# A change to a kernel

A Trainium2 kernel in Tile for eight cores. Each change is traced through the code before it is run; then its result is given, and at the end why.

## The inputs

From the reference program:

~~~python
kernel_name = 'mk_adj_resnorm_d2_adj_r2_957858'
~~~

The reference program's inputs, by name, type and shape, before any split over the cores:

~~~text
x: bfloat16 [16, 512, 512]
adj: bfloat16 [16, 512, 512]
L0_gnn_router_w: bfloat16 [512, 4]
L0_gnn_router_b: bfloat16 [4]
L0_gnn_expert_w: bfloat16 [4, 512, 512]
L0_gnn_bn_gamma: bfloat16 [4, 512]
L0_gnn_bn_beta: bfloat16 [4, 512]
L1_gnn_Wq: bfloat16 [512, 512]
L1_gnn_Wk: bfloat16 [512, 512]
L1_gnn_Wv: bfloat16 [512, 512]
L1_gnn_Wo: bfloat16 [512, 512]
~~~

## The kernel

This version passes the check below.

~~~python
import contextlib
from collections import deque
import numpy as np
import concourse.bass as bass
from concourse import mybir
from concourse.kernels.custom_comms.operand import get_peer_info
from concourse.libnrt import ArmIdentity
F32 = mybir.dt.float32
BF16 = mybir.dt.bfloat16
I32 = mybir.dt.int32
AF = mybir.ActivationFunctionType
ALU = mybir.AluOpType
AX = mybir.AxisListType
PE = mybir.EngineType.PE
POOL = mybir.EngineType.Pool
ACT = mybir.EngineType.Activation
DVE = mybir.EngineType.DVE
SP = mybir.EngineType.SP
NB = 2
N = 512
D = 512
T = 4
NE = 4
NH = 16
HD = 32
BN_EPS = 1e-5
LN_EPS = 1e-5
GROUPS = [list(range(8))]
def input_shard_spec():
    return {
        "x": (("core_a", "core_b", "hbm"), None, None),
        "adj": (("core_a", "core_b", "hbm"), None, None),
    }
def kernel(tc, ins, outs):
    nc = tc.nc
    x, adj, out = ins["x"], ins["adj"], outs[0]
    pid = nc.sync.partition_id()
    ident_np = np.eye(128, dtype=np.float32)
    sel_np = np.zeros((128, 16), np.float32)
    for p in range(128):
        sel_np[p, p % 8] = 1.0
    sel_np[0:8, 8] = 1.0
    sel_np[8:16, 9] = 1.0
    sel_np[:, 10:14] = np.arange(4)[None, :]
    ident_d = nc.inline_tensor(ident_np, "ident_f32")
    sel_d = nc.inline_tensor(sel_np, "sel_f32")
    pa_of = {}
    for k in range(128):
        a = ArmIdentity(k, n=128)
        pa_of[a.logical] = a.pa
    with contextlib.ExitStack() as st:
        cp = st.enter_context(tc.sbuf_pool(name="const", bufs=1))
        wp = st.enter_context(tc.sbuf_pool(name="work", bufs=1))
        pp = st.enter_context(tc.sbuf_pool(name="probs", bufs=2))
        sp = st.enter_context(tc.sbuf_pool(name="small", bufs=2))
        ps = st.enter_context(tc.psum_pool(name="ps", bufs=5))
        po = st.enter_context(tc.psum_pool(name="po", bufs=2))
        pf = st.enter_context(tc.psum_pool(name="pf", bufs=1))
        def bank(dt=F32):
            return ps.tile([128, 512 if dt == F32 else 1024], dt, name="s", tag="s")
        def olbank(dt=F32):
            return po.tile([128, 512 if dt == F32 else 1024], dt, name="ol", tag="ol")
        def fbank():
            return pf.tile([128, 512], F32, name="f", tag="f")
        st.enter_context(tc.manual_schedule(engines={PE, ACT, DVE, SP}))
        nc.scalar.preload_act_table_set("natural_log_exp_and_others")
        xn = [wp.tile([128, T, D], BF16, name=f"xn{b}", tag=f"A{b}") for b in range(NB)]
        an = [wp.tile([128, T, N], BF16, name=f"an{b}", tag=f"B{b}") for b in range(NB)]
        identf = cp.tile([128, 128], F32, name="identf")
        self32 = cp.tile([128, 16], F32, name="self32")
        rwb = cp.tile([128, T, NE], BF16, name="rwb")
        rbb = cp.tile([128, NE], BF16, name="rbb")
        gb = cp.tile([32, 128], BF16, name="gb")
        wraw = {}
        nc.scalar.dma_start(out=identf[:], in_=ident_d[:, :])
        for b in range(NB):
            xv = x[b].rearrange("(t p) d -> p t d", p=128)
            av_ = adj[b].rearrange("(t p) m -> p t m", p=128)
            if b == 0:
                for i in range(2):
                    nc.sync.dma_start(out=xn[b][:, 2 * i : 2 * i + 2, :], in_=xv[:, 2 * i : 2 * i + 2, :])
                for i in range(2):
                    nc.sync.dma_start(out=an[b][:, 2 * i : 2 * i + 2, :], in_=av_[:, 2 * i : 2 * i + 2, :])
            else:
                nc.sync.dma_start(out=xn[b][:], in_=xv)
                nc.sync.dma_start(out=an[b][:], in_=av_)
        nc.scalar.dma_start(out=rwb[:], in_=ins["L0_gnn_router_w"][:, :].rearrange("(t p) e -> p t e", p=128))
        nc.scalar.dma_start(out=rbb[:], in_=ins["L0_gnn_router_b"][:].partition_broadcast(128))
        nc.gpsimd.dma_start(out=self32[:], in_=sel_d[:, :])
        nc.gpsimd.dma_start(out=gb[0:16, :], in_=ins["L0_gnn_bn_gamma"][:, :].rearrange("e (t k) -> (e t) k", k=128))
        nc.gpsimd.dma_start(out=gb[16:32, :], in_=ins["L0_gnn_bn_beta"][:, :].rearrange("e (t k) -> (e t) k", k=128))
        warm = cp.tile([128, 512], BF16, name="warm")
        nc.vector.memset(warm[:], 0.0)
        def warm_pe(n):
            w = olbank()
            for _ in range(n):
                nc.tensor.matmul(w[:], lhsT=warm[:, 0:128], rhs=warm[:], start=True, stop=True)
        warm_pe(9)
        ones_f = cp.tile([128, 128], F32, name="ones_f")
        nc.vector.memset(ones_f[:], 1.0)
        ones32 = cp.tile([128, 32], BF16, name="ones32")
        nc.vector.memset(ones32[:], 1.0)
        eps = cp.tile([128, 1], F32, name="eps")
        nc.vector.memset(eps[:], LN_EPS)
        identb = cp.tile([128, 128], BF16, name="identb")
        nc.vector.tensor_copy(identb[:], identf[:])
        rwf = cp.tile([128, T, NE], F32, name="rwf")
        nc.vector.tensor_copy(rwf[:], rwb[:])
        def rsqrt_eps(dst, src):
            nc.scalar.activation(dst, src, AF.Ln, bias=eps[:])
            nc.scalar.activation(dst, dst, AF.Exp, scale=-0.5)
        xT = [wp.tile([128, T, N], BF16, name=f"xT{b}", tag=f"X{b}") for b in range(NB)]
        aT = [wp.tile([128, T, N], BF16, name=f"aT{b}", tag=f"D{b}") for b in range(NB)]
        eT = [wp.tile([128, T, N], BF16, name=f"eT{b}") for b in range(NB)]
        oT = [wp.tile([128, T, N], F32, name=f"oT{b}", tag=f"Z{b}") for b in range(NB)]
        tT = [wp.tile([128, T, N], BF16, name=f"tT{b}", tag=f"F{b}") for b in range(NB)]
        wsel = [wp.tile([128, T, D], BF16, name=f"wsel{b}", tag=f"C{b}") for b in range(NB)]
        ST = cp.tile([128, NB, T, 2], F32, name="ST")
        xs = cp.tile([128, NB, T], F32, name="xs")
        sc = cp.tile([1, NB, NE], F32, name="sc")
        oh1 = cp.tile([1, NB, NE], F32, name="oh1")
        oh = cp.tile([128, NB, NE], F32, name="oh")
        idx = cp.tile([1, NB], I32, name="idx")
        iota = self32[:, 10:14]
        def transpose4(src, outs_, t_outer):
            order = [(t, h) for t in range(T) for h in range(T)] if t_outer else [(t, h) for h in range(T) for t in range(T)]
            for t, h in order:
                nc.tensor.transpose(
                    outs_[h][:, t * 128 : (t + 1) * 128], src[:, t, h * 128 : (h + 1) * 128], identb[:]
                )
        def x_transpose(b):
            tps = [bank(BF16) for _ in range(T)]
            transpose4(xn[b], tps, b == 0)
            for h in range(T):
                nc.scalar.activation(xT[b][:, h, :], tps[h][:, 0:512], AF.Copy, accum_out=xs[:, b, h : h + 1])
        def adj_transpose(b):
            tps = [bank(BF16), olbank(BF16), olbank(BF16), bank(BF16)]
            transpose4(an[b], tps, b == 0)
            for m in range(T):
                nc.vector.tensor_copy(aT[b][:, m, :], tps[m][:, 0:512])
        def route(b):
            spm = fbank()
            for h in range(T):
                nc.tensor.matmul(
                    spm[0:1, 0:NE], lhsT=xs[:, b, h : h + 1], rhs=rwf[:, h, :], start=h == 0, stop=h == T - 1,
                )
            nc.vector.scalar_tensor_tensor(
                sc[:, b, :], spm[0:1, 0:NE], 1.0 / N, rbb[0:1, :], op0=ALU.mult, op1=ALU.add
            )
            mx = sp.tile([1, 1], F32, name="mx")
            nc.vector.tensor_reduce(mx[:], sc[:, b, :], axis=AX.X, op=ALU.max)
            pen = sp.tile([1, NE], F32, name="pen")
            nc.vector.tensor_scalar(pen[:], sc[:, b, :], mx[:], 4.0, op0=ALU.is_lt, op1=ALU.mult)
            nc.vector.tensor_tensor(pen[:], pen[:], iota[0:1, :], op=ALU.add)
            mi = sp.tile([1, 1], F32, name="mi")
            nc.vector.tensor_reduce(mi[:], pen[:], axis=AX.X, op=ALU.min)
            nc.vector.tensor_scalar_min(mi[:], mi[:], 3.0)
            nc.vector.tensor_copy(idx[:, b : b + 1], mi[:])
            nc.vector.tensor_scalar(oh1[:, b, :], iota[0:1, :], mi[:], None, op0=ALU.is_equal)
            ev = nc.sync.value_load(idx[0:1, b : b + 1], min_val=0, max_val=NE - 1)
            nc.sync.dma_start(
                out=wsel[b][:],
                in_=ins["L0_gnn_expert_w"][bass.ds(ev, 1), :, :].rearrange("e (t p) k -> p (e t) k", p=128),
            )
        def agg(b, extra_dve=None):
            for h in range(T):
                tps = bank()
                for m in range(T):
                    nc.tensor.matmul(
                        tps[:], lhsT=xn[b][:, m, h * 128 : (h + 1) * 128], rhs=aT[b][:, m, :],
                        start=m == 0, stop=m == T - 1,
                    )
                nc.vector.tensor_copy(tT[b][:, h, :], tps[:])
                if extra_dve:
                    extra_dve(h)
        def expert(b, extra_act=None, extra_dve=None):
            for k in range(T):
                ops = bank()
                for h in range(T):
                    nc.tensor.matmul(
                        ops[:], lhsT=wsel[b][:, h, k * 128 : (k + 1) * 128], rhs=tT[b][:, h, :],
                        start=h == 0, stop=h == T - 1,
                    )
                nc.scalar.activation(oT[b][:, k, :], ops[:], AF.Copy)
                bs = sp.tile([128, 6], F32, name="bs")
                nc.vector.bn_stats(bs[:], oT[b][:, k, :])
                nc.vector.bn_aggr(ST[:, b, k, :], bs[:])
                if extra_act:
                    extra_act(k)
                if extra_dve:
                    extra_dve(k)
        rsw = {w: cp.tile([128, T], F32, name=f"rs{w}") for w in ("Wq", "Wk", "Wv")}
        def row_mean(w, t):
            junk = sp.tile([128, D], BF16, name="junk")
            nc.scalar.activation(junk[:], wraw[w][:, t, :], AF.Copy, scale=1.0 / D, accum_out=rsw[w][:, t : t + 1])
        def center(w, t):
            nc.vector.tensor_scalar(wraw[w][:, t, :], wraw[w][:, t, :], rsw[w][:, t : t + 1], None, op0=ALU.subtract)
        def load_w(w):
            wraw[w] = wp.tile([128, T, D], BF16, name=f"raw{w}", tag=f"R{w}")
            nc.sync.dma_start(out=wraw[w][:], in_=ins[f"L1_gnn_{w}"][:, :].rearrange("(t p) h -> p t h", p=128))
        x_transpose(0)
        adj_transpose(0)
        route(0)
        agg(0)
        load_w("Wq")
        x_transpose(1)
        adj_transpose(1)
        route(1)
        for w in ("Wk", "Wv", "Wo"):
            load_w(w)
        ohp = fbank()
        nc.tensor.matmul(
            ohp[:, 0 : NB * NE], lhsT=ones_f[0:1, :], rhs=oh1[:].rearrange("p b e -> p (b e)"), start=True, stop=True
        )
        nc.vector.tensor_copy(oh[:].rearrange("p b e -> p (b e)"), ohp[:, 0 : NB * NE])
        ohs = cp.tile([16, NE], F32, name="ohs")
        nc.vector.tensor_scalar(ohs[:], oh[0:16, 0, :], self32[0:16, 8:9], None, op0=ALU.mult)
        nc.vector.scalar_tensor_tensor(ohs[:], oh[0:16, 1, :], self32[0:16, 9:10], ohs[:], op0=ALU.mult, op1=ALU.add)
        oha = cp.tile([128, NE], F32, name="oha")
        with tc.collective(replica_groups=GROUPS, shared_outs=[oha[:]], sems=1) as cc:
            (recv,) = cc.sems
            inc = cc.remote_dma_broadcast_einops(oha[:], ohs[:], remote_sem=recv, repeat="R p f -> S (R p) f")
            cc.wait_inc(recv, inc, acquire=[oha[:]])
        expert(0, extra_act=lambda k: row_mean("Wq", k))
        for t in range(T):
            row_mean("Wk", t)
        nc.scalar.activation(eT[0][:], aT[0][:], AF.Exp, scale=2.0)
        agg(1, extra_dve=lambda h: center("Wq", h))
        expert(1, extra_act=lambda k: row_mean("Wv", k), extra_dve=lambda k: center("Wk", k))
        sq = cp.tile([128, NB, T], F32, name="sq")
        nc.vector.tensor_tensor(sq[:], ST[:, :, :, 0], ST[:, :, :, 0], op=ALU.mult)
        nc.vector.tensor_tensor(ST[:, :, :, 1], ST[:, :, :, 1], sq[:], op=ALU.add)
        sps = fbank()
        nc.tensor.transpose(sps[0:16, 0:128], ST[:].rearrange("p b t s -> p (b t s)"), identf[:])
        stm = cp.tile([16, 128], F32, name="stm")
        nc.vector.tensor_copy(stm[:], sps[0:16, 0:128])
        sta = cp.tile([128, 128], F32, name="sta")
        with tc.collective(replica_groups=GROUPS, shared_outs=[sta[:]], sems=1) as cc:
            (recv,) = cc.sems
            inc = cc.remote_dma_broadcast_einops(sta[:], stm[:], remote_sem=recv, repeat="R p f -> S (R p) f")
            cc.wait_inc(recv, inc, acquire=[sta[:]])
        wT = {w: wp.tile([128, T, D], BF16, name=f"wT{w}") for w in ("Wq", "Wk", "Wv", "Wo")}
        def transpose_w(w):
            for h in range(T):
                tp = bank(BF16)
                for t in range(T):
                    nc.tensor.transpose(tp[:, t * 128 : (t + 1) * 128], wraw[w][:, t, h * 128 : (h + 1) * 128], identb[:])
                if h % 2:
                    nc.scalar.activation(wT[w][:, h, :], tp[:, 0:512], AF.Copy)
                else:
                    nc.vector.tensor_copy(wT[w][:, h, :], tp[:, 0:512])
        transpose_w("Wk")
        match = cp.tile([128, NB], F32, name="match")
        mtmp = cp.tile([128, NB, NE], F32, name="mtmp")
        nc.vector.tensor_tensor(
            mtmp[:], oh[:], oha[:].unsqueeze(1).to_broadcast([128, NB, NE]), op=ALU.mult
        )
        nc.vector.tensor_reduce(match[:], mtmp[:], axis=AX.X, op=ALU.add)
        cps = olbank()
        nc.tensor.matmul(cps[:, 0:NB], lhsT=ones_f[:], rhs=match[:], start=True, stop=True)
        gps = olbank(BF16)
        nc.tensor.transpose(gps[:, 0:32], gb[:], identb[0:32, 0:32])
        transpose_w("Wq")
        cnt = cp.tile([128, NB], F32, name="cnt")
        rcnt = cp.tile([128, NB], F32, name="rcnt")
        nc.vector.tensor_scalar(cnt[:], cps[:, 0:NB], 0.125, 1.0 / N, op0=ALU.mult, op1=ALU.max)
        nc.vector.reciprocal(rcnt[:], cnt[:])
        nc.vector.tensor_tensor(match[:], match[:], rcnt[:], op=ALU.mult)
        selm = cp.tile([128, NB, 8], F32, name="selm")
        nc.vector.tensor_tensor(
            selm[:], match[:].unsqueeze(2).to_broadcast([128, NB, 8]),
            self32[:, 0:8].unsqueeze(1).to_broadcast([128, NB, 8]), op=ALU.mult,
        )
        gbT = cp.tile([128, 2, NE, T], F32, name="gbT")
        nc.vector.tensor_copy(gbT[:], gps[:, 0:32].rearrange("p (a e t) -> p a e t", a=2, e=NE))
        gsel = cp.tile([128, 2, NB, T], F32, name="gsel")
        for b in range(NB):
            gtmp = sp.tile([128, 2, T, NE], F32, name="gtmp")
            nc.vector.tensor_tensor(
                gtmp[:],
                gbT[:].rearrange("p a e t -> p a t e"),
                oh[:, b, :].unsqueeze(1).unsqueeze(1).to_broadcast([128, 2, T, NE]),
                op=ALU.mult,
            )
            nc.vector.tensor_reduce(gsel[:, :, b, :], gtmp[:], axis=AX.X, op=ALU.add)
        nc.scalar.activation(eT[1][:], aT[1][:], AF.Exp, scale=2.0)
        pst = fbank()
        nc.tensor.matmul(pst[:, 0:16], lhsT=sta[:], rhs=selm[:].rearrange("p b c -> p (b c)"), start=True, stop=True)
        mv = pst[:, 0:16].rearrange("p (b t s) -> p b t s", b=NB, s=2)
        m2 = cp.tile([128, NB, T], F32, name="m2")
        mean = cp.tile([128, NB, T], F32, name="mean")
        nc.vector.tensor_copy(mean[:], mv[:, :, :, 0])
        nc.vector.tensor_tensor(m2[:], mean[:], mean[:], op=ALU.mult)
        nc.vector.tensor_tensor(m2[:], mv[:, :, :, 1], m2[:], op=ALU.subtract)
        av = cp.tile([128, NB, T], F32, name="av")
        bv = cp.tile([128, NB, T], F32, name="bv")
        rsqrt_eps(av[:], m2[:])
        nc.vector.tensor_tensor(av[:], av[:], gsel[:, 0], op=ALU.mult)
        nc.vector.tensor_tensor(bv[:], mean[:], av[:], op=ALU.mult)
        nc.vector.tensor_tensor(bv[:], gsel[:, 1], bv[:], op=ALU.subtract)
        for t in range(T):
            center("Wv", t)
        transpose_w("Wv")
        transpose_w("Wo")
        G = [[wp.tile([128, 7, 2, D], BF16, name=f"G{b}{h}") for h in range(2)] for b in range(NB)]
        ob = [wp.tile([128, T, D], BF16, name=f"ob{b}", tag=["RWv", "RWo"][b]) for b in range(NB)]
        oTn = [wp.tile([128, T, N], BF16, name=f"oTn{b}", tag=["RWq", "RWk"][b]) for b in range(NB)]
        zT = [wp.tile([128, T, N], BF16, name=f"zT{b}", tag=f"F{b}") for b in range(NB)]
        zs = [wp.tile([128, T, N], BF16, name=f"zs{b}", tag=f"C{b}") for b in range(NB)]
        qT = [wp.tile([128, T, N], BF16, name=f"qT{b}", tag=f"A{b}") for b in range(NB)]
        kT = [wp.tile([128, T, N], BF16, name=f"kT{b}", tag=f"B{b}") for b in range(NB)]
        V = [wp.tile([128, T, D], BF16, name=f"V{b}", tag=f"D{b}") for b in range(NB)]
        rstd = [cp.tile([128, T], F32, name=f"rstd{b}") for b in range(NB)]
        rbc = [wp.tile([128, N], F32, name=f"rbc{b}") for b in range(NB)]
        zq = {}
        ys = {}
        def y_tile(b, k):
            y = ys[b, k] = sp.tile([128, N], BF16, name="y", bufs=4)
            nc.scalar.activation(y[:], oT[b][:, k, :], AF.Relu, scale=av[:, b, k : k + 1], bias=bv[:, b, k : k + 1])
        def z_tile(b, k, eng):
            if k == 0:
                zq[b] = wp.tile([128, T, N], BF16, name=f"zq{b}", tag="zq")
            nc.vector.tensor_tensor(zT[b][:, k, :], ys.pop((b, k))[:], xT[b][:, k, :], op=ALU.add)
            eng.tensor_tensor(zq[b][:, k, :], zT[b][:, k, :], zT[b][:, k, :], op=ALU.mult)
        def stats_mm(b, f, ks=range(T)):
            for k in ks:
                for t in range(T):
                    for i, src in enumerate((zT[b], zq[b])):
                        nc.tensor.matmul(
                            f[:, 2 * t + i : 2 * t + i + 1], lhsT=src[:, k, t * 128 : (t + 1) * 128],
                            rhs=ones32[:, 0:1], start=k == 0 and t == 0 and i == 0,
                            stop=k == T - 1 and t == T - 1 and i == 1,
                        )
        mzs, vzs = {}, {}
        def stats_dve(b, f):
            mz = mzs[b] = cp.tile([128, T, 2], F32, name=f"mz{b}")
            nc.vector.tensor_scalar(mz[:].rearrange("p t i -> p (t i)"), f[:, 0 : 2 * T], 1.0 / D, None, op0=ALU.mult)
            vz = vzs[b] = cp.tile([128, T], F32, name=f"vz{b}")
            nc.vector.tensor_tensor(vz[:], mz[:, :, 0], mz[:, :, 0], op=ALU.mult)
            nc.vector.tensor_tensor(vz[:], mz[:, :, 1], vz[:], op=ALU.subtract)
        def stats_act(b):
            rsqrt_eps(rstd[b][:], vzs[b][:])
        def bcast_mm(b, f):
            for t in range(T):
                nc.tensor.matmul(
                    f[:, t * 128 : (t + 1) * 128], lhsT=rstd[b][:, t : t + 1].to_broadcast([128, 128]), rhs=identf[:],
                    start=True, stop=True,
                )
        def bcast_post(b, f):
            nc.vector.tensor_copy(rbc[b][:], f[:])
        def zscale(b):
            for k in range(T):
                nc.gpsimd.tensor_tensor(zs[b][:, k, :], zT[b][:, k, :], rbc[b][:], op=ALU.mult)
        def qk_mm(b, d, w, f):
            for h in range(T):
                nc.tensor.matmul(
                    f[:], lhsT=wT[w][:, h, d * 128 : (d + 1) * 128], rhs=zT[b][:, h, :], start=h == 0, stop=h == T - 1
                )
        def qk_post(b, d, w, f):
            dst = qT if w == "Wq" else kT
            nc.vector.tensor_tensor(dst[b][:, d, :], f[:], rbc[b][:], op=ALU.mult)
        def v_mm(b, t, f):
            for h in range(T):
                nc.tensor.matmul(
                    f[:], lhsT=zT[b][:, h, t * 128 : (t + 1) * 128], rhs=wT["Wv"][:, h, :], start=h == 0, stop=h == T - 1
                )
        def v_post(b, t, f):
            nc.vector.tensor_scalar(V[b][:, t, :], f[:], rstd[b][:, t : t + 1], None, op0=ALU.mult)
        def wo_mm(b, t, f, ds=range(T), first=True, last=True):
            for d in ds:
                nc.tensor.matmul(
                    f[:], lhsT=oTn[b][:, d, t * 128 : (t + 1) * 128], rhs=wT["Wo"][:, d, :],
                    start=first and d == ds[0], stop=False if not last else d == ds[-1],
                )
        def res_mm(b, t, f):
            for k in range(T):
                nc.tensor.matmul(
                    f[:, k * 128 : (k + 1) * 128], lhsT=zs[b][:, k, t * 128 : (t + 1) * 128], rhs=identb[:],
                    start=k == 0, stop=False,
                )
        lnv = {}
        def ln_copy(b, t, f):
            z2 = lnv[b, t] = sp.tile([128, D], F32, name="z2"), sp.tile([128, 3], F32, name="mvt")
            nc.vector.tensor_copy(z2[0][:], f[:])
        def ln_stats(b, t, src=None):
            z2, mvt = lnv[b, t]
            bs = sp.tile([128, 6], F32, name="lbs")
            nc.vector.bn_stats(bs[:], z2[:])
            nc.vector.bn_aggr(mvt[:, 0:2], bs[:])
        def ln_act(b, t):
            mvt = lnv[b, t][1]
            rsqrt_eps(mvt[:, 2:3], mvt[:, 1:2])
        def ln_out(b, t):
            z2, mvt = lnv.pop((b, t))
            nc.vector.tensor_scalar(
                ob[b][:, t, :], z2[:], mvt[:, 0:1], mvt[:, 2:3], op0=ALU.subtract, op1=ALU.mult
            )
        outv = out[:, :, :].rearrange("(r b) (t p) c -> b p r t c", b=NB, p=128)
        def send(b, half, cc):
            recv = cc.sems[2 * b + half]
            g = G[b][half]
            t0 = 2 * half
            for arm in tc.SwitchCoreId([POOL], n=128):
                r = arm.logical % 8
                base = arm.logical - r
                root = pa_of[base]
                if r == 0:
                    total = 0
                    for s in range(1, 8):
                        total += get_peer_info(pa_of[base + s], root).peer_dma_mask.bit_count()
                    cc.wait_entry_barrier(synchronizes=[g[:]])
                    cc.wait_inc(recv, total, acquire=[g[:]])
                else:
                    info = get_peer_info(arm.pa, root)
                    cc.remote_dma(
                        g[:, r - 1].rearrange("p t c -> p (t c)"),
                        ob[b][:, t0 : t0 + 2, :].rearrange("p t c -> p (t c)"),
                        remote_sem=recv, pid=info.peer_pid, routing_id=info.peer_routing_id,
                        dma_engine_mask=info.peer_dma_mask,
                    )
            nc.sync.dma_start(out=outv[b, :, 0, t0 : t0 + 2], in_=ob[b][:, t0 : t0 + 2, :], cond=pid == 0)
            for r in range(1, 8):
                nc.sync.dma_start(out=outv[b, :, r, t0 : t0 + 2], in_=g[:, r - 1], cond=pid == 0)
        units = deque()
        early, dve_jobs, act_jobs = {}, {}, {}
        def unit(mm, dve):
            units.append((mm, dve))
        def run_pe(g):
            if units:
                mm, dve = units.popleft()
                f = fbank()
                mm(f)
                early.setdefault(g + 1, []).append(lambda: dve(f, g + 1))
        def run(jobs, g):
            for fn in jobs.pop(g, []):
                fn()
        def qk_unit(b, d, w):
            unit(lambda f: qk_mm(b, d, w, f), lambda f, g: qk_post(b, d, w, f))
        def v_unit(b, t):
            unit(lambda f: v_mm(b, t, f), lambda f, g: v_post(b, t, f))
        def wo_unit(b, t, cc):
            def mm(f):
                res_mm(b, t, f)
                wo_mm(b, t, f, first=False)
            def post(f, g):
                ln_copy(b, t, f)
                dve_jobs.setdefault(g, []).append(lambda: ln_stats(b, t))
                act_jobs.setdefault(g + 1, []).append(lambda: ln_act(b, t))
                def finish():
                    ln_out(b, t)
                    if t % 2:
                        send(b, t // 2, cc)
                dve_jobs.setdefault(g + 1, []).append(finish)
            unit(mm, post)
        groups = [(b, half, q, mp) for b in range(NB) for half in range(2) for q in range(T) for mp in range(2)]
        p2s, ols = {}, {}
        def scores(g):
            b, half, q, mp = groups[g]
            n0 = half * 256
            tiles = [bank() for _ in range(4)]
            for mi in range(2):
                m = 2 * mp + mi
                for j in range(4):
                    nc.tensor.matmul(
                        tiles[j][:, mi * 256 : mi * 256 + 256],
                        lhsT=kT[b][32 * j : 32 * j + 32, q, m * 128 : (m + 1) * 128],
                        rhs=qT[b][32 * j : 32 * j + 32, q, n0 : n0 + 256],
                        start=True, stop=True,
                    )
            p = pp.tile([128, 4, 2, 256], BF16, name="p", bufs=2)
            p2 = pp.tile([128, 4, 2, 256], BF16, name="p2", bufs=3)
            run(early, g)
            for j in range(4):
                nc.scalar.activation(
                    p[:, j], tiles[j][:].rearrange("p (a n) -> p a n", a=2), AF.Exp, scale=float(D) ** -0.5
                )
                if j % 2:
                    nc.vector.tensor_tensor(
                        p2[:, j - 1 : j + 1], p[:, j - 1 : j + 1],
                        eT[b][:, 2 * mp : 2 * mp + 2, n0 : n0 + 256].unsqueeze(1).to_broadcast([128, 2, 2, 256]),
                        op=ALU.mult,
                    )
            p2s[g] = p2
        def pv(g):
            b, half, q, mp = groups[g]
            if mp == 0:
                ols[g] = olbank()
            ol = ols[g - mp]
            p2 = p2s.pop(g)
            for mi in range(2):
                m = 2 * mp + mi
                for j in range(4):
                    h = 4 * q + j
                    nc.tensor.matmul(
                        ol[32 * j : 32 * j + 32, 0:256], lhsT=V[b][:, m, h * 32 : h * 32 + 32], rhs=p2[:, j, mi, :],
                        start=m == 0, stop=False,
                    )
                for j in range(4):
                    nc.tensor.matmul(
                        ol[32 * j : 32 * j + 32, 256:512], lhsT=ones32[:], rhs=p2[:, j, mi, :],
                        start=False, stop=m == T - 1,
                    )
        def normalize(g):
            b, half, q, mp = groups[g]
            if mp == 1:
                ol = ols.pop(g - 1)
                lr = sp.tile([128, 256], F32, name="lr")
                nc.scalar.activation(lr[:], ol[:, 256:512], AF.Ln)
                nc.scalar.activation(lr[:], lr[:], AF.Exp, scale=-1.0)
                nc.vector.tensor_tensor(
                    oTn[b][:, q, half * 256 : half * 256 + 256], ol[:, 0:256], lr[:], op=ALU.mult
                )
        with tc.collective(
            replica_groups=GROUPS, shared_outs=[G[b][h][:] for b in range(NB) for h in range(2)], sems=4,
            alternate_barrier_sems=True,
        ) as cc:
            fk, fq, fk1, f = olbank(), olbank(), bank(), fbank()
            for k in range(T):
                y_tile(0, k)
                z_tile(0, k, nc.vector)
                for w, d, dst in (("Wk", 0, fk), ("Wq", 0, fq), ("Wk", 1, fk1)):
                    nc.tensor.matmul(
                        dst[:], lhsT=wT[w][:, k, d * 128 : d * 128 + 128], rhs=zT[0][:, k, :], start=k == 0, stop=k == T - 1
                    )
                stats_mm(0, f, [k])
            y_tile(1, 0)
            y_tile(1, 1)
            stats_dve(0, f)
            stats_act(0)
            fv0 = bank()
            v_mm(0, 0, fv0)
            fb = bank()
            bcast_mm(0, fb)
            nc.scalar.activation(rbc[0][:], fb[:], AF.Copy)
            fv1 = fbank()
            v_mm(0, 1, fv1)
            qk_post(0, 0, "Wk", fk)
            qk_post(0, 0, "Wq", fq)
            qk_post(0, 1, "Wk", fk1)
            for t, fv in ((0, fv0), (1, fv1)):
                nc.scalar.activation(V[0][:, t, :], fv[:], AF.Copy, scale=rstd[0][:, t : t + 1])
            late_v = {}
            def v_late():
                for t in (2, 3):
                    late_v[t] = olbank()
                    v_mm(0, t, late_v[t])
                early.setdefault(1, []).extend([lambda t=t: v_post(0, t, late_v[t]) for t in (2, 3)])
            qk_unit(0, 1, "Wq")
            for d in (2, 3):
                qk_unit(0, d, "Wk")
                qk_unit(0, d, "Wq")
            def stats_post(f, g):
                stats_dve(1, f)
                act_jobs.setdefault(g, []).append(lambda: stats_act(1))
            unit(lambda f: stats_mm(1, f), stats_post)
            v_unit(1, 0)
            unit(lambda f: bcast_mm(1, f), lambda f, g: bcast_post(1, f))
            v_unit(1, 1)
            v_unit(1, 2)
            wo_unit(0, 0, cc)
            wo_unit(0, 1, cc)
            for d in (0, 1):
                qk_unit(1, d, "Wk")
                qk_unit(1, d, "Wq")
            v_unit(1, 3)
            for d in (2, 3):
                qk_unit(1, d, "Wk")
                qk_unit(1, d, "Wq")
            wo_unit(0, 2, cc)
            wo_unit(0, 3, cc)
            last = len(groups) - 1
            dve_jobs[0] = [lambda: z_tile(1, 0, nc.gpsimd)]
            dve_jobs[1] = [lambda: z_tile(1, 1, nc.gpsimd), lambda: y_tile(1, 2)]
            dve_jobs[2] = [lambda: z_tile(1, 2, nc.gpsimd), lambda: y_tile(1, 3)]
            dve_jobs[3] = [lambda: z_tile(1, 3, nc.gpsimd)]
            dve_jobs.setdefault(4, []).append(lambda: zscale(0))
            dve_jobs.setdefault(15, []).append(lambda: zscale(1))
            for g in range(last + 1):
                if g == 26:
                    wo_unit(1, 0, cc)
                    wo_unit(1, 1, cc)
                scores(g)
                run(act_jobs, g)
                if g == 0:
                    v_late()
                if g >= 2:
                    pv(g - 2)
                run_pe(g)
                run(dve_jobs, g)
                if g >= 2:
                    normalize(g - 2)
            pv(last - 1)
            assert not units and not early
            tails = {}
            for t in (2, 3):
                tails[t] = bank()
                res_mm(1, t, tails[t])
                wo_mm(1, t, tails[t], ds=range(0, 3), first=False, last=False)
            pv(last)
            normalize(last)
            for t in (2, 3):
                wo_mm(1, t, tails[t], ds=range(3, 4), first=False)
                lnv[1, t] = tails[t], sp.tile([128, 3], F32, name="mvt")
                ln_stats(1, t)
            for t in (2, 3):
                ln_act(1, t)
            for t in (2, 3):
                ln_out(1, t)
            send(1, 1, cc)
~~~

## The check

Each version is built for the chip and then run in the instruction-level simulator with its race detector on. The run must end, and the outputs must be finite and agree with the reference within bounds. A version can fail by a data race, a semaphore race, a deadlock, NaN or inf, wrong values, a read of memory that it has not written, or a refusal by the build. The simulator fills memory that was never written with NaN and refuses most reads of bytes that still belong to an earlier tile. Tile gives a tile its slot at its first write; tiles of one tag take their slots in the order in which the code first writes them, while other ready work may be reordered; a deadlock over slots is found when the kernel is built.

## Change 1, to the kernel above

~~~diff
--- before.py
+++ after.py
@@ -72,6 +72,9 @@
         rbb = cp.tile([128, NE], BF16, name="rbb")
         gb = cp.tile([32, 128], BF16, name="gb")
         wraw = {}
+        def load_w(w):
+            wraw[w] = wp.tile([128, T, D], BF16, name=f"raw{w}", tag=f"R{w}")
+            nc.sync.dma_start(out=wraw[w][:], in_=ins[f"L1_gnn_{w}"][:, :].rearrange("(t p) h -> p t h", p=128))
         nc.scalar.dma_start(out=identf[:], in_=ident_d[:, :])
         for b in range(NB):
             xv = x[b].rearrange("(t p) d -> p t d", p=128)
@@ -84,6 +87,8 @@
             else:
                 nc.sync.dma_start(out=xn[b][:], in_=xv)
                 nc.sync.dma_start(out=an[b][:], in_=av_)
+        for w in ("Wq", "Wk"):
+            load_w(w)
         nc.scalar.dma_start(out=rwb[:], in_=ins["L0_gnn_router_w"][:, :].rearrange("(t p) e -> p t e", p=128))
         nc.scalar.dma_start(out=rbb[:], in_=ins["L0_gnn_router_b"][:].partition_broadcast(128))
         nc.gpsimd.dma_start(out=self32[:], in_=sel_d[:, :])
@@ -183,7 +188,7 @@
                     )
                 nc.scalar.activation(oT[b][:, k, :], ops[:], AF.Copy)
                 bs = sp.tile([128, 6], F32, name="bs")
-                nc.vector.bn_stats(bs[:], oT[b][:, k, :])
+                nc.vector.bn_stats(bs[:], ops[:])
                 nc.vector.bn_aggr(ST[:, b, k, :], bs[:])
                 if extra_act:
                     extra_act(k)
@@ -195,18 +200,16 @@
             nc.scalar.activation(junk[:], wraw[w][:, t, :], AF.Copy, scale=1.0 / D, accum_out=rsw[w][:, t : t + 1])
         def center(w, t):
             nc.vector.tensor_scalar(wraw[w][:, t, :], wraw[w][:, t, :], rsw[w][:, t : t + 1], None, op0=ALU.subtract)
-        def load_w(w):
-            wraw[w] = wp.tile([128, T, D], BF16, name=f"raw{w}", tag=f"R{w}")
-            nc.sync.dma_start(out=wraw[w][:], in_=ins[f"L1_gnn_{w}"][:, :].rearrange("(t p) h -> p t h", p=128))
         x_transpose(0)
         adj_transpose(0)
         route(0)
+        for t in range(T):
+            row_mean("Wq", t)
         agg(0)
-        load_w("Wq")
         x_transpose(1)
         adj_transpose(1)
         route(1)
-        for w in ("Wk", "Wv", "Wo"):
+        for w in ("Wv", "Wo"):
             load_w(w)
         ohp = fbank()
         nc.tensor.matmul(
@@ -221,12 +224,36 @@
             (recv,) = cc.sems
             inc = cc.remote_dma_broadcast_einops(oha[:], ohs[:], remote_sem=recv, repeat="R p f -> S (R p) f")
             cc.wait_inc(recv, inc, acquire=[oha[:]])
-        expert(0, extra_act=lambda k: row_mean("Wq", k))
+        expert(0, extra_act=lambda k: row_mean("Wk", k))
         for t in range(T):
-            row_mean("Wk", t)
-        nc.scalar.activation(eT[0][:], aT[0][:], AF.Exp, scale=2.0)
+            row_mean("Wv", t)
+        nc.scalar.activation(eT[0][:, 0:2], aT[0][:, 0:2], AF.Exp, scale=2.0)
         agg(1, extra_dve=lambda h: center("Wq", h))
-        expert(1, extra_act=lambda k: row_mean("Wv", k), extra_dve=lambda k: center("Wk", k))
+        match = cp.tile([128, NB], F32, name="match")
+        mtmp = cp.tile([128, NB, NE], F32, name="mtmp")
+        nc.vector.tensor_tensor(
+            mtmp[:], oh[:], oha[:].unsqueeze(1).to_broadcast([128, NB, NE]), op=ALU.mult
+        )
+        nc.vector.tensor_reduce(match[:], mtmp[:], axis=AX.X, op=ALU.add)
+        expert(1, extra_dve=lambda k: center("Wk", k) if k < 3 else None)
+        wT = {w: wp.tile([128, T, D], BF16, name=f"wT{w}") for w in ("Wq", "Wk", "Wv", "Wo")}
+        def transpose_w(w, act=(1, 3), tiles=range(T)):
+            for h in tiles:
+                tp = bank(BF16)
+                for t in range(T):
+                    nc.tensor.transpose(tp[:, t * 128 : (t + 1) * 128], wraw[w][:, t, h * 128 : (h + 1) * 128], identb[:])
+                if h in act:
+                    nc.scalar.activation(wT[w][:, h, :], tp[:, 0:512], AF.Copy)
+                else:
+                    nc.vector.tensor_copy(wT[w][:, h, :], tp[:, 0:512])
+        transpose_w("Wo", act=range(T))
+        cps = olbank()
+        nc.tensor.matmul(cps[:, 0:NB], lhsT=ones_f[:], rhs=match[:], start=True, stop=True)
+        gps = olbank(BF16)
+        nc.tensor.transpose(gps[:, 0:32], gb[:], identb[0:32, 0:32])
+        transpose_w("Wq", act=(0, 1), tiles=range(2))
+        nc.scalar.activation(eT[0][:, 2:4], aT[0][:, 2:4], AF.Exp, scale=2.0)
+        nc.scalar.activation(eT[1][:, 2:4], aT[1][:, 2:4], AF.Exp, scale=2.0)
         sq = cp.tile([128, NB, T], F32, name="sq")
         nc.vector.tensor_tensor(sq[:], ST[:, :, :, 0], ST[:, :, :, 0], op=ALU.mult)
         nc.vector.tensor_tensor(ST[:, :, :, 1], ST[:, :, :, 1], sq[:], op=ALU.add)
@@ -239,28 +266,6 @@
             (recv,) = cc.sems
             inc = cc.remote_dma_broadcast_einops(sta[:], stm[:], remote_sem=recv, repeat="R p f -> S (R p) f")
             cc.wait_inc(recv, inc, acquire=[sta[:]])
-        wT = {w: wp.tile([128, T, D], BF16, name=f"wT{w}") for w in ("Wq", "Wk", "Wv", "Wo")}
-        def transpose_w(w):
-            for h in range(T):
-                tp = bank(BF16)
-                for t in range(T):
-                    nc.tensor.transpose(tp[:, t * 128 : (t + 1) * 128], wraw[w][:, t, h * 128 : (h + 1) * 128], identb[:])
-                if h % 2:
-                    nc.scalar.activation(wT[w][:, h, :], tp[:, 0:512], AF.Copy)
-                else:
-                    nc.vector.tensor_copy(wT[w][:, h, :], tp[:, 0:512])
-        transpose_w("Wk")
-        match = cp.tile([128, NB], F32, name="match")
-        mtmp = cp.tile([128, NB, NE], F32, name="mtmp")
-        nc.vector.tensor_tensor(
-            mtmp[:], oh[:], oha[:].unsqueeze(1).to_broadcast([128, NB, NE]), op=ALU.mult
-        )
-        nc.vector.tensor_reduce(match[:], mtmp[:], axis=AX.X, op=ALU.add)
-        cps = olbank()
-        nc.tensor.matmul(cps[:, 0:NB], lhsT=ones_f[:], rhs=match[:], start=True, stop=True)
-        gps = olbank(BF16)
-        nc.tensor.transpose(gps[:, 0:32], gb[:], identb[0:32, 0:32])
-        transpose_w("Wq")
         cnt = cp.tile([128, NB], F32, name="cnt")
         rcnt = cp.tile([128, NB], F32, name="rcnt")
         nc.vector.tensor_scalar(cnt[:], cps[:, 0:NB], 0.125, 1.0 / N, op0=ALU.mult, op1=ALU.max)
@@ -283,7 +288,13 @@
                 op=ALU.mult,
             )
             nc.vector.tensor_reduce(gsel[:, :, b, :], gtmp[:], axis=AX.X, op=ALU.add)
-        nc.scalar.activation(eT[1][:], aT[1][:], AF.Exp, scale=2.0)
+        center("Wk", 3)
+        for t in range(T):
+            center("Wv", t)
+        transpose_w("Wq", tiles=(2, 3))
+        transpose_w("Wk")
+        transpose_w("Wv")
+        warm_pe(2)
         pst = fbank()
         nc.tensor.matmul(pst[:, 0:16], lhsT=sta[:], rhs=selm[:].rearrange("p b c -> p (b c)"), start=True, stop=True)
         mv = pst[:, 0:16].rearrange("p (b t s) -> p b t s", b=NB, s=2)
@@ -298,11 +309,9 @@
         nc.vector.tensor_tensor(av[:], av[:], gsel[:, 0], op=ALU.mult)
         nc.vector.tensor_tensor(bv[:], mean[:], av[:], op=ALU.mult)
         nc.vector.tensor_tensor(bv[:], gsel[:, 1], bv[:], op=ALU.subtract)
-        for t in range(T):
-            center("Wv", t)
-        transpose_w("Wv")
-        transpose_w("Wo")
-        G = [[wp.tile([128, 7, 2, D], BF16, name=f"G{b}{h}") for h in range(2)] for b in range(NB)]
+        warm_pe(7)
+        chunks = [(0, 0, 2), (0, 2, 2), (1, 0, 2), (1, 2, 1), (1, 3, 1)]
+        G = [wp.tile([128, 7, nt, D], BF16, name=f"G{i}") for i, (_, _, nt) in enumerate(chunks)]
         ob = [wp.tile([128, T, D], BF16, name=f"ob{b}", tag=["RWv", "RWo"][b]) for b in range(NB)]
         oTn = [wp.tile([128, T, N], BF16, name=f"oTn{b}", tag=["RWq", "RWk"][b]) for b in range(NB)]
         zT = [wp.tile([128, T, N], BF16, name=f"zT{b}", tag=f"F{b}") for b in range(NB)]
@@ -342,9 +351,8 @@
             rsqrt_eps(rstd[b][:], vzs[b][:])
         def bcast_mm(b, f):
             for t in range(T):
-                nc.tensor.matmul(
-                    f[:, t * 128 : (t + 1) * 128], lhsT=rstd[b][:, t : t + 1].to_broadcast([128, 128]), rhs=identf[:],
-                    start=True, stop=True,
+                nc.tensor.transpose(
+                    f[:, t * 128 : (t + 1) * 128], rstd[b][:, t : t + 1].to_broadcast([128, 128]), identf[:]
                 )
         def bcast_post(b, f):
             nc.vector.tensor_copy(rbc[b][:], f[:])
@@ -396,10 +404,10 @@
                 ob[b][:, t, :], z2[:], mvt[:, 0:1], mvt[:, 2:3], op0=ALU.subtract, op1=ALU.mult
             )
         outv = out[:, :, :].rearrange("(r b) (t p) c -> b p r t c", b=NB, p=128)
-        def send(b, half, cc):
-            recv = cc.sems[2 * b + half]
-            g = G[b][half]
-            t0 = 2 * half
+        def send(i, cc):
+            recv = cc.sems[i]
+            g = G[i]
+            b, t0, nt = chunks[i]
             for arm in tc.SwitchCoreId([POOL], n=128):
                 r = arm.logical % 8
                 base = arm.logical - r
@@ -414,13 +422,13 @@
                     info = get_peer_info(arm.pa, root)
                     cc.remote_dma(
                         g[:, r - 1].rearrange("p t c -> p (t c)"),
-                        ob[b][:, t0 : t0 + 2, :].rearrange("p t c -> p (t c)"),
+                        ob[b][:, t0 : t0 + nt, :].rearrange("p t c -> p (t c)"),
                         remote_sem=recv, pid=info.peer_pid, routing_id=info.peer_routing_id,
                         dma_engine_mask=info.peer_dma_mask,
                     )
-            nc.sync.dma_start(out=outv[b, :, 0, t0 : t0 + 2], in_=ob[b][:, t0 : t0 + 2, :], cond=pid == 0)
+            nc.sync.dma_start(out=outv[b, :, 0, t0 : t0 + nt], in_=ob[b][:, t0 : t0 + nt, :], cond=pid == 0)
             for r in range(1, 8):
-                nc.sync.dma_start(out=outv[b, :, r, t0 : t0 + 2], in_=g[:, r - 1], cond=pid == 0)
+                nc.sync.dma_start(out=outv[b, :, r, t0 : t0 + nt], in_=g[:, r - 1], cond=pid == 0)
         units = deque()
         early, dve_jobs, act_jobs = {}, {}, {}
         def unit(mm, dve):
@@ -430,7 +438,7 @@
                 mm, dve = units.popleft()
                 f = fbank()
                 mm(f)
-                early.setdefault(g + 1, []).append(lambda: dve(f, g + 1))
+                early.setdefault(g, []).append(lambda: dve(f, g))
         def run(jobs, g):
             for fn in jobs.pop(g, []):
                 fn()
@@ -448,103 +456,110 @@
                 act_jobs.setdefault(g + 1, []).append(lambda: ln_act(b, t))
                 def finish():
                     ln_out(b, t)
-                    if t % 2:
-                        send(b, t // 2, cc)
+                    for i, (cb, t0, nt) in enumerate(chunks):
+                        if (cb, t0 + nt - 1) == (b, t):
+                            send(i, cc)
                 dve_jobs.setdefault(g + 1, []).append(finish)
             unit(mm, post)
-        groups = [(b, half, q, mp) for b in range(NB) for half in range(2) for q in range(T) for mp in range(2)]
+        groups = []
+        for b, n0, nw in ((0, 0, 256), (0, 256, 256), (1, 0, 256), (1, 256, 128), (1, 384, 128)):
+            for q in range(T):
+                for m0 in range(0, T, 512 // nw):
+                    groups.append((b, n0, nw, q, range(m0, m0 + 512 // nw)))
         p2s, ols = {}, {}
         def scores(g):
-            b, half, q, mp = groups[g]
-            n0 = half * 256
+            b, n0, nw, q, ms = groups[g]
             tiles = [bank() for _ in range(4)]
-            for mi in range(2):
-                m = 2 * mp + mi
+            for i, m in enumerate(ms):
                 for j in range(4):
                     nc.tensor.matmul(
-                        tiles[j][:, mi * 256 : mi * 256 + 256],
+                        tiles[j][:, i * nw : (i + 1) * nw],
                         lhsT=kT[b][32 * j : 32 * j + 32, q, m * 128 : (m + 1) * 128],
-                        rhs=qT[b][32 * j : 32 * j + 32, q, n0 : n0 + 256],
+                        rhs=qT[b][32 * j : 32 * j + 32, q, n0 : n0 + nw],
                         start=True, stop=True,
                     )
-            p = pp.tile([128, 4, 2, 256], BF16, name="p", bufs=2)
-            p2 = pp.tile([128, 4, 2, 256], BF16, name="p2", bufs=3)
-            run(early, g)
+            return tiles
+        def probs(g, tiles):
+            b, n0, nw, q, ms = groups[g]
+            nm = len(ms)
+            p = pp.tile([128, 4, nm, nw], BF16, name="p", bufs=2)
+            p2 = pp.tile([128, 4, nm, nw], BF16, name="p2", bufs=3)
             for j in range(4):
                 nc.scalar.activation(
-                    p[:, j], tiles[j][:].rearrange("p (a n) -> p a n", a=2), AF.Exp, scale=float(D) ** -0.5
+                    p[:, j], tiles[j][:].rearrange("p (a n) -> p a n", a=nm), AF.Exp, scale=float(D) ** -0.5
                 )
                 if j % 2:
-                    nc.vector.tensor_tensor(
-                        p2[:, j - 1 : j + 1], p[:, j - 1 : j + 1],
-                        eT[b][:, 2 * mp : 2 * mp + 2, n0 : n0 + 256].unsqueeze(1).to_broadcast([128, 2, 2, 256]),
-                        op=ALU.mult,
-                    )
+                    for i in range(0, nm, 2):
+                        nc.vector.tensor_tensor(
+                            p2[:, j - 1 : j + 1, i : i + 2], p[:, j - 1 : j + 1, i : i + 2],
+                            eT[b][:, ms[0] + i : ms[0] + i + 2, n0 : n0 + nw].unsqueeze(1).to_broadcast([128, 2, 2, nw]),
+                            op=ALU.mult,
+                        )
+                if j == 1:
+                    run(early, g)
             p2s[g] = p2
         def pv(g):
-            b, half, q, mp = groups[g]
-            if mp == 0:
-                ols[g] = olbank()
-            ol = ols[g - mp]
+            b, n0, nw, q, ms = groups[g]
+            if ms[0] == 0:
+                ols[b, n0, q] = olbank()
+            ol = ols[b, n0, q]
             p2 = p2s.pop(g)
-            for mi in range(2):
-                m = 2 * mp + mi
+            for i, m in enumerate(ms):
                 for j in range(4):
                     h = 4 * q + j
                     nc.tensor.matmul(
-                        ol[32 * j : 32 * j + 32, 0:256], lhsT=V[b][:, m, h * 32 : h * 32 + 32], rhs=p2[:, j, mi, :],
+                        ol[32 * j : 32 * j + 32, 0:nw], lhsT=V[b][:, m, h * 32 : h * 32 + 32], rhs=p2[:, j, i, :],
                         start=m == 0, stop=False,
                     )
                 for j in range(4):
                     nc.tensor.matmul(
-                        ol[32 * j : 32 * j + 32, 256:512], lhsT=ones32[:], rhs=p2[:, j, mi, :],
+                        ol[32 * j : 32 * j + 32, nw : 2 * nw], lhsT=ones32[:], rhs=p2[:, j, i, :],
                         start=False, stop=m == T - 1,
                     )
         def normalize(g):
-            b, half, q, mp = groups[g]
-            if mp == 1:
-                ol = ols.pop(g - 1)
-                lr = sp.tile([128, 256], F32, name="lr")
-                nc.scalar.activation(lr[:], ol[:, 256:512], AF.Ln)
+            b, n0, nw, q, ms = groups[g]
+            if ms[-1] == T - 1:
+                ol = ols.pop((b, n0, q))
+                lr = sp.tile([128, nw], F32, name="lr")
+                nc.scalar.activation(lr[:], ol[:, nw : 2 * nw], AF.Ln)
                 nc.scalar.activation(lr[:], lr[:], AF.Exp, scale=-1.0)
-                nc.vector.tensor_tensor(
-                    oTn[b][:, q, half * 256 : half * 256 + 256], ol[:, 0:256], lr[:], op=ALU.mult
-                )
+                nc.vector.tensor_tensor(oTn[b][:, q, n0 : n0 + nw], ol[:, 0:nw], lr[:], op=ALU.mult)
         with tc.collective(
-            replica_groups=GROUPS, shared_outs=[G[b][h][:] for b in range(NB) for h in range(2)], sems=4,
+            replica_groups=GROUPS, shared_outs=[g[:] for g in G], sems=len(G),
             alternate_barrier_sems=True,
         ) as cc:
-            fk, fq, fk1, f = olbank(), olbank(), bank(), fbank()
             for k in range(T):
                 y_tile(0, k)
+            y_tile(1, 0)
+            fk, fq, f = olbank(), olbank(), fbank()
+            for k in range(T):
                 z_tile(0, k, nc.vector)
-                for w, d, dst in (("Wk", 0, fk), ("Wq", 0, fq), ("Wk", 1, fk1)):
-                    nc.tensor.matmul(
-                        dst[:], lhsT=wT[w][:, k, d * 128 : d * 128 + 128], rhs=zT[0][:, k, :], start=k == 0, stop=k == T - 1
-                    )
+                for w, dst in (("Wk", fk), ("Wq", fq)):
+                    nc.tensor.matmul(dst[:], lhsT=wT[w][:, k, 0:128], rhs=zT[0][:, k, :], start=k == 0, stop=k == T - 1)
                 stats_mm(0, f, [k])
-            y_tile(1, 0)
-            y_tile(1, 1)
+            nc.scalar.activation(eT[1][:, 0:2], aT[1][:, 0:2], AF.Exp, scale=2.0)
             stats_dve(0, f)
             stats_act(0)
-            fv0 = bank()
-            v_mm(0, 0, fv0)
+            fk1 = bank()
+            qk_mm(0, 1, "Wk", fk1)
             fb = bank()
             bcast_mm(0, fb)
             nc.scalar.activation(rbc[0][:], fb[:], AF.Copy)
-            fv1 = fbank()
-            v_mm(0, 1, fv1)
+            fv0, fv1 = bank(), fbank()
+            v_mm(0, 0, fv0)
             qk_post(0, 0, "Wk", fk)
             qk_post(0, 0, "Wq", fq)
             qk_post(0, 1, "Wk", fk1)
-            for t, fv in ((0, fv0), (1, fv1)):
-                nc.scalar.activation(V[0][:, t, :], fv[:], AF.Copy, scale=rstd[0][:, t : t + 1])
+            y_tile(1, 1)
+            nc.scalar.activation(V[0][:, 0, :], fv0[:], AF.Copy, scale=rstd[0][:, 0:1])
+            s0 = scores(0)
+            v_mm(0, 1, fv1)
+            early.setdefault(0, []).append(lambda: v_post(0, 1, fv1))
             late_v = {}
-            def v_late():
-                for t in (2, 3):
-                    late_v[t] = olbank()
-                    v_mm(0, t, late_v[t])
-                early.setdefault(1, []).extend([lambda t=t: v_post(0, t, late_v[t]) for t in (2, 3)])
+            for t in (2, 3):
+                late_v[t] = olbank()
+                v_mm(0, t, late_v[t])
+                early.setdefault(t - 2, []).append(lambda t=t: v_post(0, t, late_v[t]))
             qk_unit(0, 1, "Wq")
             for d in (2, 3):
                 qk_unit(0, d, "Wk")
@@ -553,10 +568,9 @@
                 stats_dve(1, f)
                 act_jobs.setdefault(g, []).append(lambda: stats_act(1))
             unit(lambda f: stats_mm(1, f), stats_post)
-            v_unit(1, 0)
             unit(lambda f: bcast_mm(1, f), lambda f, g: bcast_post(1, f))
-            v_unit(1, 1)
-            v_unit(1, 2)
+            for t in range(T - 1):
+                v_unit(1, t)
             wo_unit(0, 0, cc)
             wo_unit(0, 1, cc)
             for d in (0, 1):
@@ -569,9 +583,9 @@
             wo_unit(0, 2, cc)
             wo_unit(0, 3, cc)
             last = len(groups) - 1
-            dve_jobs[0] = [lambda: z_tile(1, 0, nc.gpsimd)]
-            dve_jobs[1] = [lambda: z_tile(1, 1, nc.gpsimd), lambda: y_tile(1, 2)]
-            dve_jobs[2] = [lambda: z_tile(1, 2, nc.gpsimd), lambda: y_tile(1, 3)]
+            dve_jobs[0] = [lambda: z_tile(1, 0, nc.gpsimd), lambda: y_tile(1, 2)]
+            dve_jobs[1] = [lambda: z_tile(1, 1, nc.gpsimd), lambda: y_tile(1, 3)]
+            dve_jobs[2] = [lambda: z_tile(1, 2, nc.gpsimd)]
             dve_jobs[3] = [lambda: z_tile(1, 3, nc.gpsimd)]
             dve_jobs.setdefault(4, []).append(lambda: zscale(0))
             dve_jobs.setdefault(15, []).append(lambda: zscale(1))
@@ -579,31 +593,30 @@
                 if g == 26:
                     wo_unit(1, 0, cc)
                     wo_unit(1, 1, cc)
-                scores(g)
-                run(act_jobs, g)
-                if g == 0:
-                    v_late()
+                if g == 30:
+                    wo_unit(1, 2, cc)
+                tiles = scores(g) if g else s0
                 if g >= 2:
                     pv(g - 2)
                 run_pe(g)
+                probs(g, tiles)
+                run(act_jobs, g)
                 run(dve_jobs, g)
                 if g >= 2:
                     normalize(g - 2)
             pv(last - 1)
-            assert not units and not early
-            tails = {}
-            for t in (2, 3):
-                tails[t] = bank()
-                res_mm(1, t, tails[t])
-                wo_mm(1, t, tails[t], ds=range(0, 3), first=False, last=False)
+            normalize(last - 1)
+            run(act_jobs, last + 1)
+            run(dve_jobs, last + 1)
+            assert not units and not early and not act_jobs and not dve_jobs
+            tail = bank()
+            res_mm(1, 3, tail)
+            wo_mm(1, 3, tail, ds=range(0, 3), first=False, last=False)
             pv(last)
             normalize(last)
-            for t in (2, 3):
-                wo_mm(1, t, tails[t], ds=range(3, 4), first=False)
-                lnv[1, t] = tails[t], sp.tile([128, 3], F32, name="mvt")
-                ln_stats(1, t)
-            for t in (2, 3):
-                ln_act(1, t)
-            for t in (2, 3):
-                ln_out(1, t)
-            send(1, 1, cc)
+            wo_mm(1, 3, tail, ds=range(3, 4), first=False)
+            lnv[1, 3] = tail, sp.tile([128, 3], F32, name="mvt")
+            ln_stats(1, 3)
+            ln_act(1, 3)
+            ln_out(1, 3)
+            send(4, cc)
~~~

### Trace

1. Hunks in order.
- `load_w` moves up; Wq and Wk load right after x and adj on the SP queue (tags RWq, RWk).
- `bn_stats` reads PSUM `ops` instead of `oT`.
- `row_mean("Wq")` goes before `agg(0)`, Wk's into `expert(0)`, Wv's after it.
- `eT` exps are split in halves; `match` moves before `expert(1)`; `transpose_w` gains `act` and `tiles` and is reordered.
- `center("Wk", 3)` and `center("Wv")` move; `warm_pe(2)` and `warm_pe(7)` use tag "ol".
- `G` becomes five chunks with five semaphores.
- `bcast_mm` uses transpose.
- Unit posts run in the same group; `scores` and `probs` are split; groups get a width `nw`.
- The lead-in reorders y tiles, fk1, fv0, fv1 and late_v; the tail handles only t=3.

2. Weights. SP issues xn, an, Wq, Wk, later wsel[0], wsel[1], Wv, Wo. `rsw` is made before `x_transpose(0)`, so row_mean Wq finds it. Centers: Wq h=0..3 in `agg(1)`, Wk 0..2 in `expert(1)`, Wk 3 and Wv 0..3 after `gsel`. `transpose_w("Wq", ..., tiles=range(2))` comes after `agg(1)`, so all four rows are centered. Tiles (2, 3), Wk and Wv come after the last centers. Wo needs no centering. Every `wT` block is written once before use: Wq 0,1 then 2,3, the others 0..3.

3. Does `bn_stats(bs[:], ops[:])` collide with the ACT copy of the same bank? The Trainium skill's PSUM page says even read against read in one bank and quadrant raises an error. Both accesses are to one tile, and Tile orders any same-bank pair of two engines within a tensor. VectorE may read fp32 from PSUM, with one PSUM input here. `oT` is F32, so the values agree.

4. `match` before `expert(1)` makes DVE wait for `oha`. The broadcast source `ohs` is written on DVE earlier on every core, so no core withholds its send. `cps` on PE follows `expert(1)` and needs only `match`. cps and gps hold the two "ol" slots until `cnt` and `gbT` on DVE; `warm_pe(2)` comes after Wv's transposes, and those DVE reads precede the copies these transposes wait for. No cycle appears.

5. `eT`: [0][0:2] precedes `agg(1)`, [0][2:4] and [1][2:4] follow Wq's first tiles, [1][0:2] sits in the last collective block. The last reads `aT[1]` (slot D1) before `V[1]` takes that slot at g=7. All halves are written before the groups that read them (0 and 16).

6. y tiles: `bufs=4`, but `y_tile(0,0..3)` and then `y_tile(1, 0)` make five writes before any printed read. Is it a slot deadlock? The fifth, on ACT, waits for release of y(0,0), read by `z_tile(0, 0, nc.vector)` on DVE. That DVE instruction needs y(0,0), xT[0] and zT[0]'s slot F0 (freed by `expert(0)`). None depends on an ACT instruction at or after y(1,0). DVE passes, and ACT continues. y(1,1) then needs only y(0,1), long read.

7. Lead-in banks, tag "s", five slots: fk1, fb, fv0, s0[0], s0[1], then s0[2] and s0[3] need slots freed by fk1, fb or fv0. That copy follows `stats_act(0)`, which follows stats_mm. scores(0) itself needs kT and qT d=0, from qk_posts before it. No bank waits on scores(0).

8. Tag "f", one slot: f (stats 0), freed by `stats_dve(0, f)`; fv1 next; then the unit tile of `run_pe(0)` is written before the printed read of fv1, which sits in `early[0]`. PE: scores(0), v_mm(0,1), v_mm(0,2), v_mm(0,3), then blocks on fv1. DVE: p2 product for j=0,1, then `early[0]` = v_post 1, v_post 2, qk_post. The product needs ACT exps of s0, already issued on PE before the block. v_post(0,1) runs and PE resumes; qk_post comes after v_post in the list. The block opens. late_v 2 and 3 take both "ol" slots after fk and fq are posted; freed in g=0 and g=1, before pv(0) at g=2.

9. Groups: 8+8+8+4+4 = 32, last = 31. Units: g=0 Wq1; 1..4 d=2,3; 5 stats; 6 bcast; 7,8,9 V 0..2; 10,11 wo 0,1; 12..15 d=0,1; 16 V3; 17..20 d=2,3; 21,22 wo 2,3.
- scores(2) needs Wq1 from g=0; scores(6) needs Wq3 from g=4.
- scores(16) needs g=13, scores(20) g=18, scores(22) g=20. pv(16) at g=18 needs V3 from g=16.
- wo(0,0) at 10 needs normalize(7), at 9. wo(0,2) at 21 needs normalize(15), at 17.
- wo(1,0) at 26 needs normalize(23), at 25. wo(1,2) at 30 needs columns 256:384, groups 24..27, normalize(27) at 29.
- stats_mm(1) at 5 needs z(1,3) from 3; bcast at 6 needs stats_act(1), run after probs(5).

10. Steady state: PE runs scores(g), pv(g-2), unit(g). DVE's post at g waits for unit(g), which needs pv(g-2), which needs p2(g-2), earlier on DVE. Its "f" slot comes from the post of g-1. For nw=128 each pv takes a fresh "ol" bank; pv(g-2) needs the one of g-4, normalized at g-2. p2(g) needs pv(g-3), earlier on PE. All point backwards.

11. Indices at nw=128: tile columns i*128 for i=0..3, p viewed [128,4,4,128], the same 4 KiB as before; eT slices i=0 and 2. ol uses 0:128 and 128:256. The `start=m == 0` matmul clears the bank's bits in quadrant j; the ones matmul then overwrites and later adds. Right sums.

12. `bcast_mm`: out[i,j] = in[j,i] = rstd[j], the same as the former product. Input, identity and PSUM are F32, matching the rule that a transpose writes its input dtype. The zero-step operand was already a stationary operand.

13. Chunks: 7×(2+2+2+1+1)×1024 bytes = 57344, the former total. finish sends 0 at t=1, 1 at t=3, 2 at (1,1), 3 at (1,2) in g=31, 4 at the end. Each has its own semaphore, and `total` counts mask bits, independent of nt. The collective helper's bound on `sems` is not printed.

14. Tail: normalize(30) precedes `wo_mm(... ds=range(0, 3))`, which needs q=0..2 from groups 28..30. The job dictionaries are empty at the assert: wo(1,2) filled act_jobs[31] and dve_jobs[31], both popped at g=31. tail's start occurs once; the later `wo_mm` matmuls add. lnv[1,3] uses its own mvt.

15. Weighing: no certain fault is found. The riskiest new accesses are the fifth y tile, closed by `z_tile(0, k, nc.vector)` on another engine, and the unit tile over fv1, closed by v_post first in `early[0]`. A pass is forecast, with the out-of-order slot waits as the remaining doubt.

Verdict before the run: it passes the check (chance of passing: 83 in 100).

### Result

The version passed the check.

## Why change 1 passed

A near version deadlocked:

~~~text
concourse.bass_interp.DeadlockException: Deadlock detected!
Tile V1_689 (needed by I-1170, InstTensorScalarPtr from kernel.py::375) is waiting for a slot of tag 'D1' of pool 'work' (bufs=1); all of that tag's slots are held by aT1_170.
Tile f_1207 (needed by I-1208, InstMatmult from kernel.py::371) is waiting for a slot of tag 'f' (without tag= or offset=, a tile's tag is its name) of pool 'pf' (bufs=1); all of that tag's slots are held by f_1160.
If the tiles on a line above must be live at the same time, raise bufs= for their tag or give some of them another tag.
[cut]
~~~

From that version to this one:

~~~diff
--- before.py
+++ after.py
@@ -254,4 +254,5 @@
         transpose_w("Wq", act=(0, 1), tiles=range(2))
         nc.scalar.activation(eT[0][:, 2:4], aT[0][:, 2:4], AF.Exp, scale=2.0)
+        nc.scalar.activation(eT[1][:, 2:4], aT[1][:, 2:4], AF.Exp, scale=2.0)
         sq = cp.tile([128, NB, T], F32, name="sq")
         nc.vector.tensor_tensor(sq[:], ST[:, :, :, 0], ST[:, :, :, 0], op=ALU.mult)
@@ -587,5 +588,4 @@
             dve_jobs[2] = [lambda: z_tile(1, 2, nc.gpsimd)]
             dve_jobs[3] = [lambda: z_tile(1, 3, nc.gpsimd)]
-            act_jobs[12] = [lambda: nc.scalar.activation(eT[1][:, 2:4], aT[1][:, 2:4], AF.Exp, scale=2.0)]
             dve_jobs.setdefault(4, []).append(lambda: zscale(0))
             dve_jobs.setdefault(15, []).append(lambda: zscale(1))
~~~

The place that could most easily break is slot D1 of pool "work" (bufs=1). `aT1` and `V1` share it, so `V[1]` cannot be first written until every read of `aT[1]` is done. Its first write is the post of `v_unit(1, 0)`, the unit of g=7, run on DVE inside `probs(7, ...)`.

The near version read `aT[1][:, 2:4]` in `act_jobs[12]`, on ACT after `probs(12, ...)`. DVE therefore stops at g=7 on `V1_689`, which the message says waits for `aT1_170`. The unit's "f" tile stays held, so the matmul of the next unit (likely `f_1207` behind `f_1160`) stops PE at g=8, before `scores(12)`. ACT cannot reach the read that would free D1: a cycle, found while building, so nothing reaches a chip.

Here both halves are read early: `nc.scalar.activation(eT[1][:, 2:4], aT[1][:, 2:4], ...)` after Wq's first two tiles, and `eT[1][:, 0:2]` in the lead-in before `stats_act(0)`. Both precede g=7 in ACT's order and neither depends on a later unit. In the original kernel the single whole-tile `eT[1]` exp before `pst` gave the same protection.

The deciding rule, from the check's text and the message: a tile gets its slot at its first write, and with `bufs=1` only once the older tile of its tag is released.

The trace in hindsight. The forecast was right. Step 5 decided it: `aT[1]` is read "before `V[1]` takes that slot at g=7". The near version's message confirms that D1 pairing; step 15 nevertheless ranked the fifth y tile and fv1 as riskiest. Step 9 is false where it says "pv(16) at g=18 needs V3 from g=16": group 16 has `ms` = 0, 1, so V3 is first needed by pv(17) at g=19. The margin is larger than stated, and nothing changes. The pass settles the doubts over the fifth y tile, fv1 and the out-of-order slot waits for the build, and the unprinted bound on `sems`, which step 13 left open.

To carry over. When a read is moved or split across a software-pipelined loop, find the next tile of the same tag and the group of its first write. Check that the old tile's last read does not sit, on any in-order engine, behind work that itself waits for that write.
